# A change to a kernel

A Trainium2 kernel in raw Bass. Each change is traced through the code before it is run; then its result is given, and at the end why.

## The inputs

The reference program's inputs, by name, type and shape:

~~~text
L0_attn_x: float32 [16, 512, 128]
L0_attn_W_in: float32 [128, 512]
L0_attn_b_in: float32 [512]
L0_attn_conv_w: float32 [256, 1, 4]
L0_attn_conv_b: float32 [256]
L0_attn_W_x: float32 [256, 32]
L0_attn_b_x: float32 [32]
L0_attn_W_dt: float32 [256, 256]
L0_attn_b_dt: float32 [256]
L0_attn_A_log: float32 [256, 16]
L0_attn_D: float32 [256]
L0_attn_W_out: float32 [256, 128]
L0_attn_b_out: float32 [128]
L0_ffn_router_w: float32 [8, 128]
L0_ffn_w1: float32 [8, 128, 512]
L0_ffn_b1: float32 [8, 512]
L0_ffn_w2: float32 [8, 512, 128]
L0_ffn_b2: float32 [8, 128]
L1_attn_w_kv: float32 [128, 256]
L1_attn_w_q: float32 [64, 128]
L1_attn_b_q: float32 [64]
L1_attn_w_out: float32 [128, 128]
L1_attn_b_out: float32 [128]
L1_ffn_w_gate: int32 [384, 128]
L1_ffn_w_up: int32 [384, 128]
L1_ffn_w_down: int32 [128, 384]
~~~

## The kernel

This version passes the check below. Parts that the changes do not touch are left out, as marked.

~~~python
import concourse.bass as bass
from concourse import mybir
from contextlib import ExitStack
class Steps:
    def __init__(self, sem, names):
        self.sem, self.names, self.per = sem, list(names), len(names)
    def upto(self, group, name):
        return group * self.per + self.names.index(name) + 1
class Group:
    def __init__(self, off, reg=None, stride=2):
        self.off, self.reg, self.stride, self.par = off, reg, stride, off % 2
    def __add__(self, k):
        return Group(self.off + k, self.reg, self.stride)
    def __sub__(self, k):
        return self + -k
    def __mul__(self, k):
        return k * self.off if self.reg is None else self.reg * (self.stride * k) + k * self.off
    __rmul__ = __mul__
    def __floordiv__(self, k):
        return Group(self.off // k, self.reg, self.stride // k)
    def least(self, k):
        return self.off >= k
def prog(nc, P):
# ... lines 24 to 31 left out
    B, L, D = x.shape
    DI = P["L0_attn_W_dt"].shape[0]
    NH = DI // 128
# ... lines 35 to 41 left out
    SEQ = 2
    G = B // SEQ
# ... lines 44 to 48 left out
    KH, KF = HG // 128, FF // 128
# ... lines 50 to 57 left out
    with ctx:
# ... lines 59 to 83 left out
        w_b = sb("w_b", [128, NH, 96])
# ... lines 85 to 166 left out
        b1 = [sb(f"b1{i}", [128, KF]) for i in range(2)]
# ... lines 168 to 233 left out
        PRE_ACT = Steps(sem("pre_act"), ["xh0", "xh1", "xh2", "xh3", "z0", "z1", "z2", "z3", "u0", "u1", "b0", "b1", "cut1",
                                         "dt0", "dt1", "spexp0", "dt2", "dt3", "spexp1", "spln0", "spln1"])
        PRE_PE = Steps(sem("pre_pe"), ["xh0", "xh1", "xh2", "xh3", "z0", "z1", "z2", "z3", "b0", "b1",
                                       "dt0", "dt1", "dt2", "dt3"])
        Z_ACT = Steps(sem("z_act"), ["silu"])
        POST_DVE = Steps(sem("post_dve"), ["yt0", "yt1", "yz0", "yz1", "res0", "res1", "stats", "aggr", "center",
# ... lines 240 to 243 left out
        POST_PE = Steps(sem("post_pe"), ["out0", "out1", "t0", "t1", "logits", "cum"])
# ... lines 245 to 272 left out
        F_DVE = Steps(sem("f_dve"), [f"h{k}" for k in range(KH)] + ["x4"])
        TU = B // BQ * TB
        def run_units(eng, unit, last):
            body = 2 * UE
            for k in range(body):
                unit(Group(k))
            with eng.Fori(0, UNITS // body - 2) as i:
                for k in range(body):
                    unit(Group(body + k, i, body))
            for k in range(UNITS - body, UNITS):
                unit(Group(k))
            last(Group(UNITS))
        A_PLACES = {1: ["t0", "t1", "q0", ""], 2: ["t2 t3", "q1", "r0 r1", "k0 k1"], 3: ["g0 g1", "g2 g3", "v0 v1", "v2"]}
        def run_last(chunk, job, unit, rows_ahead=0):
            for i in range(B // BQ):
                chunk(0, i)
                for name in ["t0", "t1 q0", "t2", "t3"][i].split():
                    job(0, name)
            for j in range(1, 1 + rows_ahead):
                for i in range(B // BQ):
                    chunk(j, i)
            for name in A_JOBS[A_JOBS.index("q1"):]:
                job(0, name)
            def places(t):
                nxt, c = t // BQ + 1, t % BQ
                def row_chunk(i):
                    if rows_ahead < nxt < TB and c < 2:
                        chunk(nxt, 2 * c + i)
                def jobs(place):
                    if nxt < TB and c >= 1:
                        for name in A_PLACES[c][place].split():
                            job(nxt, name)
                return row_chunk, jobs
            for t in range(TU + 2):
                unit(t, *places(t))
        NW = P["n_weights"]
        block = ctx.enter_context(nc.Block())
        def tiles(ap):
# ... lines 311 to 319 stand in the diff
                ("POST", "cum", 0, POST_DVE, "oc")]
        AHEAD = {"POST": -1, "PRE": 1, "NRM": 2, "Z": 0}
        JOB_AT = {(j[0], j[1]): i for i, j in enumerate(JOBS)}
        def bank(stage, name):
            return pJ[JOBS[JOB_AT[stage, name]][2]][:, :]
        def after(eng, period, stage, name):
            at = JOB_AT[stage, name]
            back = [(period, j) for j in JOBS[:at][::-1]] + [(period - 1, j) for j in JOBS[::-1]] + [(period - 2, j) for j in JOBS[::-1]] + [(period - 3, j) for j in JOBS[::-1]]
            for p, j in back:
                q = p + AHEAD[j[0]]
                exists = q.off >= 0 and (p.reg is not None or q.off < G)
                if j[2] == JOBS[at][2] and exists:
                    eng.wait_ge(j[3].sem, j[3].upto(q, j[4]))
# ... lines 333 to 339 stand in the diff
                    if main and (at.reg is not None or 0 <= at.off < G):
                        main(at, (n + lead) % N)
                    for stage, aux in stages:
# ... lines 343 to 348 stand in the diff
                period(Group(2, pair))
                period(Group(3, pair))
            for g in range(G - 2, G + 1):
                period(Group(g))
        @block.sync
        def _(sp):
            sp.dma_start(xres[:, 0:KT, :], tiles(x)[:, 0:KT, :]).then_inc(s_x, 16)
            sp.dma_start(cols[:, :], P["cols"]).then_inc(s_w, 16)
            sp.dma_start(w_in[:, :], P["L0_attn_W_in"]).then_inc(s_w, 16)
            sp.dma_start(w_dt[:, :, :], P["L0_attn_W_dt"].rearrange("(k p) n -> p k n", p=128)).then_inc(s_w, 16)
            for c in range(3):
                sp.dma_start(w_b[:, :, 32 * c:32 * c + N],
                             P["L0_attn_W_x"][:, N:2 * N].rearrange("(k p) n -> p k n", p=128)).then_inc(s_w, 16)
                sp.dma_start(w_b[:, :, 32 * c + N:32 * c + 2 * N],
                             P["L0_attn_W_x"][:, N:2 * N].rearrange("(k p) n -> p k n", p=128)).then_inc(s_w, 16)
            sp.dma_start(w_out[:, :, :], P["L0_attn_W_out"].rearrange("(k p) n -> p k n", p=128)).then_inc(s_w, 16)
            sp.dma_start(biasf, P["bias3"]).then_inc(s_w, 16)
            sp.dma_start(rt_w[:, :], P["router_wT"]).then_inc(s_w, 16)
            with sp.Fori(1, G) as g:
                sp.wait_ge(s_x, 16 * g)
                sp.dma_start(xres[:, bass.ds(g * KT, KT), :], tiles(x)[:, bass.ds(g * KT, KT), :]).then_inc(s_x, 16)
            sp.wait_ge(s_zr, 1)
            for k in range(8):
                sp.dma_start(slots_in[k * (SLOTS // 8):(k + 1) * (SLOTS // 8), :].rearrange("(p r) d -> p (r d)", p=128),
                             zero).then_inc(s_zero, 16)
            sp.wait_ge(m_scan, G * NS)
            sp.wait_ge(m_sum, G * NS)
            def weights(e):
                par = e.par
                if e.least(2):
                    sp.wait_ge(e_add, (e - 1) * UE)
                one = lambda n: P[n][bass.ds(e * 1, 1)]
                sp.dma_start(w1[par][:, :], one("L0_ffn_w1").rearrange("a d f -> d (a f)")).then_inc(s_we[par], 16)
                sp.dma_start(w2[par][:, :, :], one("L0_ffn_w2").rearrange("a (k p) d -> p (a k) d", p=128)).then_inc(s_we[par], 16)
                sp.dma_start(b1[par][:, :], one("b1T").rearrange("a p k -> p (a k)")).then_inc(s_we[par], 16)
                sp.dma_start(b2[par][:, :], one("L0_ffn_b2").to_broadcast([128, D])).then_inc(s_we[par], 16)
            def load(t):
# ... lines 386 to 389 left out
            def unit(t):
                load(t)
                if t.off % UE == 2 and (t.reg is not None or t.off < UNITS - UE):
# ... lines 393 to 407 left out
        def _(pool):
# ... lines 409 to 433 left out
            def nrm_aux(q, slot):
# ... lines 435 to 439 left out
            def pre_aux(q, slot):
                if slot == 6:
                    own = lambda name: pool.wait_ge(PRE_POOL.sem, PRE_POOL.upto(q, name))
                    done = lambda i: i.then_inc(PRE_POOL.sem, 1)
                    bs = Bs[q.par]
                    pool.wait_ge(PRE_ACT.sem, PRE_ACT.upto(q, "cut1"))
                    done(pool.tensor_tensor(Br, Bf, bs[:, :], ALU.add))
                    own("part2")
                    settle(pool)
                    done(pool.tensor_scalar(bs[:, :], Br, c_cut[1][0:96], None, ALU.mult))
                    own("cut2")
                    done(pool.tensor_tensor(Br, Br, bs[:, :], ALU.add))
                    own("part3")
                    settle(pool)
                    done(pool.tensor_copy(bs[:, :], Br))
            def post_aux(q, slot):
                if slot == 5:
                    pool.wait_ge(POST_DVE.sem, POST_DVE.upto(q, "center"))
                    pool.tensor_tensor(rstd2[:, :], veps2[:, :], half, ALU.pow).then_inc(POST_POOL.sem, 1)
                    pool.wait_ge(POST_POOL.sem, POST_POOL.upto(q, "rstd"))
                    pool.tensor_tensor(nmr2[:, :], nmean2[:, :], rstd2[:, :], ALU.mult).then_inc(POST_POOL.sem, 1)
                if slot == 13:
                    pool.wait_ge(POST_DVE.sem, POST_DVE.upto(q, "oh"))
                    if q.least(1):
                        pool.wait_ge(POST_PE.sem, POST_PE.upto(q - 1, "cum"))
                        pool.wait_ge(POST_POOL.sem, POST_POOL.upto(q - 1, f"pre{KT - 1}"))
                    settle(pool)
                    pool.tensor_copy(pre[:, 0, :], pre[:, KT, :]).then_inc(POST_POOL.sem, 1)
                    for k in range(KT):
                        pool.wait_ge(POST_POOL.sem, POST_POOL.upto(q, f"pre{k - 1}" if k else "carry"))
                        pool.tensor_tensor(pre[:, k + 1, :], pre[:, k, :], oh[:, k, :], ALU.add).then_inc(POST_POOL.sem, 1)
                if slot == 15:
                    if not q.least(1):
                        pool.wait_ge(s_zero, 16 * 8)
                    pool.wait_ge(POST_ACT.sem, POST_ACT.upto(q, "norm"))
                    pool.wait_ge(POST_DVE.sem, POST_DVE.upto(q, "sidx"))
                    settle(pool)
                    for k in range(KT):
                        pool.indirect_dma_start(out=slots_in, out_offset=bass.IndirectOffsetOnAxis(ap=sidx[:, k:k + 1], axis=0),
                                                in_=xn2[:, k, :], in_offset=None,
                                                bounds_check=SLOTS - 1, oob_is_err=False).then_inc(s_scat, 16)
            run_groups(pool, None, [("POST", post_aux), ("PRE", pre_aux), ("NRM", nrm_aux)])
# ... lines 482 to 519 left out
                pool.tensor_tensor(nrB[:, :], nmB[:, :], rsB[:, :], ALU.mult).then_inc(B_POOL.sem, 1)
            def last_unit(t, row_chunk, jobs):
                if 1 <= t <= TU:
                    norm_b(t - 1)
                row_chunk(0)
                row_chunk(1)
            gather(0, 0)
            gather(0, 1)
            run_last(chunk, lambda j, name: None, last_unit)
        @block.scalar
        def _(act):
            act.wait_ge(s_w, 16 * NW)
            act.activation(A[:, :], c_alog, ACT.Exp).then_inc(s_A, 1)
            act.wait_ge(s_A, 1)
            act.mul(A[:, :], A[:, :], -1.0)
            for h in range(NH):
                last = act.mul(tapb[:, h:h + 1], c_bin(h), c_cw(h, TAPS - 1))
            last.then_inc(s_A, 1)
            act.wait_ge(s_A, 2)
            act.wait_ge(s_cst, 1)
            act.wait_ge(s_bias, 5)
            def main(g, n):
                for h in range(NH):
                    s = NH * n + h
                    if s == 0:
                        act.wait_ge(PRE_DVE.sem, PRE_DVE.upto(g, "delta1"))
                    if g.least(1) or s >= NA:
                        act.wait_ge(m_scan, g * NS + s - NA + 1)
                    act.activation(dA[s % NA][:, :, 1:L], dl[g.par][:, h, :].rearrange("p (b t) -> p b t", b=SEQ)[:, :, 1:L],
                                   ACT.Exp, scale=A[:, N * h + n:N * h + n + 1]).then_inc(m_exp, 1)
            def nrm_aux(q, slot):
                done = lambda i: i.then_inc(NRM_ACT.sem, 1)
                if slot == 12:
                    act.wait_ge(NRM_POOL.sem, NRM_POOL.upto(q, "nmr"))
                    if q.least(3):
                        act.wait_ge(POST_PE.sem, POST_PE.upto(q - 3, "logits"))
                    for k in range(KT):
                        last = act.activation(xn[:, k, :], xres[:, bass.ds(q * KT + k, 1), :], ACT.Identity,
                                              bias=nmr[:, k:k + 1], scale=rstd[:, k:k + 1])
                    done(last)
                if slot == 13:
                    for c in range(2):
                        act.wait_ge(NRM_PE.sem, NRM_PE.upto(q, f"t{c}"))
                        if q.least(1):
                            act.wait_ge(PRE_PE.sem, PRE_PE.upto(q - 1, "z3"))
                        done(act.copy(xnT[:, c * 512:(c + 1) * 512], bank("NRM", f"t{c}")))
            def z_aux(q, slot):
                if slot == 3:
                    act.wait_ge(PRE_ACT.sem, PRE_ACT.upto(q, "z3"))
                    act.activation(zs[q.par][:, :, :], zs[q.par][:, :, :], ACT.Silu).then_inc(Z_ACT.sem, 1)
            def pre_aux(q, slot):
                par = q.par
                done = lambda i: i.then_inc(PRE_ACT.sem, 1)
                if slot in (0, 1):
                    if slot == 0 and q.least(1):
                        act.wait_ge(PRE_POOL.sem, PRE_POOL.upto(q - 1, "cast3"))
                    for j in (2 * slot, 2 * slot + 1):
                        h, c = j // 2, j % 2
                        act.wait_ge(PRE_PE.sem, PRE_PE.upto(q, f"xh{j}"))
                        act.activation(xhp[:, h, c, PAD:PAD + L], bank("PRE", f"xh{j}"), ACT.Identity, bias=c_bin(h))
                        done(act.activation(acc[:, h, c, :], bank("PRE", f"xh{j}"), ACT.Identity, bias=tapb[:, h:h + 1],
                                            scale=c_cw(h, TAPS - 1)))
                for j in {1: [0], 2: [1, 2], 3: [3]}.get(slot, []):
                    if j == 0 and q.least(2):
                        act.wait_ge(POST_DVE.sem, POST_DVE.upto(q - 2, "yz1"))
                    h, c = j // 2, j % 2
                    act.wait_ge(PRE_PE.sem, PRE_PE.upto(q, f"z{j}"))
                    done(act.activation(zs[par][:, h, c * 512:(c + 1) * 512], bank("PRE", f"z{j}"), ACT.Identity, bias=c_bin(2 + h)))
                if slot == 3:
                    act.wait_ge(PRE_DVE.sem, PRE_DVE.upto(q, f"conv{NH - 1}_{TAPS - 2}"))
                    for h in range(NH):
                        done(act.activation(u[par][:, h, :].rearrange("p (b t) -> p b t", b=SEQ), acc[:, h, :, :],
                                            ACT.Silu, bias=c_cb(h)))
                def b_out(c):
                    act.wait_ge(PRE_PE.sem, PRE_PE.upto(q, f"b{c}"))
                    done(act.activation(Bf[:, c * 512:(c + 1) * 512], bank("PRE", f"b{c}")[0:96, :], ACT.Identity, bias=c_bx[0:96]))
                def dt_out(j):
                    h, c = j // 2, j % 2
                    act.wait_ge(PRE_PE.sem, PRE_PE.upto(q, f"dt{j}"))
                    act.activation(dl[par][:, h, c * 512:(c + 1) * 512], bank("PRE", f"dt{j}"), ACT.Abs, bias=c_bdt(h))
                    done(act.activation(wu[par][:, h, c * 512:(c + 1) * 512], bank("PRE", f"dt{j}"), ACT.Relu, bias=c_bdt(h)))
                def softplus(h, func, scale, bias, wait):
# ... lines 602 to 607 left out
                if slot == 5:
                    b_out(1)
                    act.wait_ge(PRE_ACT.sem, PRE_ACT.upto(q, "b1"))
# ... lines 611 to 627 left out
            def post_aux(q, slot):
                done = lambda i: i.then_inc(POST_ACT.sem, 1)
                if slot == 6:
                    act.wait_ge(POST_POOL.sem, POST_POOL.upto(q, "nmr"))
                    if q.least(1):
                        act.wait_ge(s_scat, 16 * KT * q)
                    for k in range(KT):
                        last = act.activation(xn2[:, k, :], xres[:, bass.ds(q * KT + k, 1), :], ACT.Identity,
                                              bias=nmr2[:, k:k + 1], scale=rstd2[:, k:k + 1])
                    done(last)
                if slot in (8, 9):
                    for c in (slot - 8,):
                        act.wait_ge(POST_PE.sem, POST_PE.upto(q, f"t{c}"))
                        done(act.copy(xn2T[:, c * 512:(c + 1) * 512], bank("POST", f"t{c}")))
                if slot == 12:
                    act.wait_ge(POST_DVE.sem, POST_DVE.upto(q, "lm"))
                    done(act.activation(ex[:, :, :], lm[:, :, :], ACT.Exp))
            run_groups(act, main, [("POST", post_aux), ("PRE", pre_aux), ("Z", z_aux), ("NRM", nrm_aux)], lead=2)
            def unit(t):
                if t.off % UE == 0:
# ... lines 648 to 650 left out
                for k in range(KF):
                    act.wait_ge(e_h, t * KF + k + 1)
                    act.activation(he[t.par][:, k, :], pH[k][:, :], ACT.Gelu,
                                   bias=b1[(t // UE).par][:, k:k + 1]).then_inc(e_gelu, 1)
# ... lines 655 to 661 left out
            def job(j, name):
                kind, n = name[0], int(name[1])
                four = slice(4 * n, 4 * n + 4)
                scale, size = 1.0, 512
                if kind == "t":
                    dst = xnAT[:, four, :].rearrange("p l b -> p (l b)")
                if kind == "g":
                    dst = xnG[:, four, :].rearrange("p l b -> p (l b)")
                if kind == "q":
                    dst = q[j % 2][:, 8 * n:8 * n + 8, :].rearrange("p l c -> p (l c)")
                if kind == "r":
                    dst = qG[:, four, :].rearrange("p g b -> p (g b)")
                if kind == "v":
                    w = min(7 * C8, D - 7 * C8 * n)
                    dst, size = vv[j % 2][:, 7 * C8 * n:7 * C8 * n + w, :].rearrange("p c s -> p (c s)"), w * SL
                if kind == "k":
                    dst = kk[j % 2][:, :, :].rearrange("p (c g) s -> p g c s", c=C8)[:, four, :, :]
                    scale, size = float(DV) ** -0.5, 32 * SL
                act.wait_ge(A_PE.sem, A_PE.upto(j, name))
                if name == "q0" and j >= 2:
                    act.wait_ge(T_DVE.sem, T_DVE.upto(BQ * (j - 1) - 1, "norm"))
                src = pA[A_JOBS.index(name) % 2][:, 0:size]
                if kind == "k":
                    src = src.rearrange("p (g c s) -> p g c s", c=C8, s=SL)
                act.activation(dst, src, ACT.Copy, scale=scale).then_inc(A_ACT.sem, 1)
# ... lines 687 to 723 left out
                    silu(t - 1, 0)
                jobs(2)
                if attn:
                    silu(t - 1, 1)
                jobs(3)
            run_last(chunk, job, last_unit)
        @block.vector
        def _(dve):
            def stats(src, st, m, ve, nm, S, q):
                done = lambda i: i.then_inc(S.sem, 1)
                settle(dve)
                for k in range(KT):
                    last = dve.bn_stats(st[:, k, :], src(k))
                done(last)
                dve.wait_ge(S.sem, S.upto(q, "stats"))
                settle(dve)
                for k in range(KT):
                    last = dve.bn_aggr(m[:, k, :], st[:, k, :])
                done(last)
                dve.wait_ge(S.sem, S.upto(q, "aggr"))
                dve.tensor_scalar(ve[:, :], m[:, :, 1], EPS, None, ALU.add)
                done(dve.tensor_scalar(nm[:, :], m[:, :, 0], -1.0, None, ALU.mult))
            def main(g, n):
                par = g.par
                dve.wait_ge(m_bc, g * N + n + 1)
                if n == 0:
                    dve.wait_ge(PRE_DVE.sem, PRE_DVE.upto(g, "w1"))
                for h in range(NH):
                    if g.least(1) or n:
                        dve.wait_ge(m_scan, g * NS + NH * (n - 1) + h + 1)
                    dve.tensor_tensor(dB[h][:, :], wu[par][:, h, :], pB[:, :], ALU.mult).then_inc(m_mul, 1)
                for h in range(NH):
                    s = NH * n + h
                    dve.wait_ge(m_exp, g * NS + s + 1)
                    dve.wait_ge(m_mul, g * NS + s + 1)
                    if g.least(1) or s >= NB:
                        dve.wait_ge(m_sum, g * NS + s - NB + 1)
# ... lines 761 to 767 stand in the diff
                par = q.par
                done = lambda i: i.then_inc(PRE_DVE.sem, 1)
                if slot in (1, 2):
                    h = slot - 1
                    dve.wait_ge(PRE_ACT.sem, PRE_ACT.upto(q, f"xh{2 * h + 1}"))
                    for k in range(TAPS - 1):
                        if k:
                            dve.wait_ge(PRE_DVE.sem, PRE_DVE.upto(q, f"conv{h}_{k - 1}"))
                        done(dve.scalar_tensor_tensor(out=acc[:, h, :, :], in0=xhp[:, h, :, k:k + L], scalar=c_cw(h, k),
                                                      in1=acc[:, h, :, :], op0=ALU.mult, op1=ALU.add))
                if slot == 13:
                    for h in range(NH):
                        dve.wait_ge(PRE_ACT.sem, PRE_ACT.upto(q, f"spln{h}"))
                        done(dve.tensor_tensor(dl[par][:, h, :], dl[par][:, h, :], wu[par][:, h, :], ALU.add))
                    for h in range(NH):
                        dve.wait_ge(PRE_DVE.sem, PRE_DVE.upto(q, f"delta{h}"))
                        done(dve.tensor_tensor(wu[par][:, h, :], dl[par][:, h, :], u[par][:, h, :], ALU.mult))
            def post_aux(q, slot):
                par = q.par
                done = lambda i: i.then_inc(POST_DVE.sem, 1)
                own = lambda name: dve.wait_ge(POST_DVE.sem, POST_DVE.upto(q, name))
                row = slice(None)
                here = bass.ds(q * KT, KT)
                if slot == 0:
                    dve.wait_ge(m_sum, (q + 1) * NS)
                    if not q.least(1):
                        dve.wait_ge(s_zero, 16 * 8)
                    if q.least(1):
                        dve.wait_ge(POST_PE.sem, POST_PE.upto(q - 1, "out1"))
                    dve.wait_ge(Z_ACT.sem, Z_ACT.upto(q, "silu"))
                    for h in range(NH):
                        done(dve.scalar_tensor_tensor(out=yz[:, h, :], in0=u[par][:, h, :], scalar=c_D(h), in1=pY[h][:, :],
                                                      op0=ALU.mult, op1=ALU.add))
# ... lines 801 to 812 stand in the diff
                bc = lambda t: t[:, :].unsqueeze(2).to_broadcast([128, KT, E])
                if slot == 11:
                    pL = by_expert("logits")
                    dve.wait_ge(POST_PE.sem, POST_PE.upto(q, "logits"))
                    done(dve.tensor_reduce(mx[:, :], pL, AX.X, ALU.max))
                    own("mx")
                    done(dve.tensor_tensor(lm[:, :, :], pL, bc(mx), ALU.subtract))
                if slot == 13:
                    dve.wait_ge(POST_ACT.sem, POST_ACT.upto(q, "ex"))
                    done(dve.tensor_reduce(sm[:, :], ex[:, :, :], AX.X, ALU.add))
                    own("sm")
                    done(dve.reciprocal(pr[:, :], sm[:, :]))
                    own("lm")
                    done(dve.scalar_tensor_tensor(out=sc[:, :, :], in0=ex[:, :, :], scalar=1.0,
                                                  in1=w8[:, :].unsqueeze(1).to_broadcast([128, KT, E]),
                                                  op0=ALU.is_ge, op1=ALU.mult))
                    own("eq")
                    done(dve.tensor_reduce(ms[:, :], sc[:, :, :], AX.X, ALU.max))
                    own("ms")
                    done(dve.tensor_tensor(oh[:, :, :], sc[:, :, :], bc(ms), ALU.is_equal))
                if slot == 15:
                    dve.wait_ge(POST_PE.sem, POST_PE.upto(q, "cum"))
                    done(dve.tensor_tensor(oc[:, :, :], oh[:, :, :], by_expert("cum"), ALU.mult))
                    own("oc")
                    done(dve.tensor_reduce(rank[:, :], oc[:, :, :], AX.X, ALU.add))
                    done(dve.tensor_scalar(base[:, :], ms[:, :], float(-CAP), float(E * CAP - 1), ALU.mult, ALU.add))
                    own("base")
                    done(dve.tensor_scalar(kept[:, :], rank[:, :], float(CAP), None, ALU.is_le))
                    done(dve.tensor_scalar(lost[:, :], rank[:, :], float(CAP), float(SLOTS), ALU.is_gt, ALU.mult))
                    done(dve.tensor_tensor(srow[:, :], base[:, :], rank[:, :], ALU.add))
                    own("srow")
                    if q.least(1):
                        dve.wait_ge(s_scat, 16 * KT * q)
                    done(dve.tensor_tensor(sidx[:, :], srow[:, :], lost[:, :], ALU.add))
                    done(dve.scalar_tensor_tensor(out=grow[:, :], in0=rank[:, :], scalar=float(CAP), in1=base[:, :],
                                                  op0=ALU.min, op1=ALU.add))
                    own("grow")
                    done(dve.tensor_copy(gidx[:, here], grow[:, :]))
# ... lines 851 to 862 left out
            run_groups(dve, main, [("PRE", pre_aux), ("POST", post_aux), ("NRM", nrm_aux)])
# ... lines 864 to 880 left out
            def unit_last(t):
                if t.least(UNITS - 1) and t.reg is None:
# ... lines 883 to 984 left out
                if t < TU:
                    scores(t)
                if t >= 3:
                    x4(t - 3)
                if 1 <= t <= TU:
                    x3(t - 1)
                if t >= 2:
                    hidden(t - 2, 0)
                row_chunk(0)
                for l in range(BQ):
                    if t < TU:
                        weigh(t, l)
                    if t >= 2 and l + 1 < KH:
                        hidden(t - 2, l + 1)
                    if l == 1:
                        row_chunk(1)
                if t == TU + 1:
                    x4(t - 2)
            run_last(chunk, lambda j, name: None, last_unit)
        @block.tensor
        def _(pe):
            pe.wait_ge(s_w, 16 * NW)
            pe.wait_ge(s_sel, 3)
            pe.wait_ge(s_bias, 5)
            def bcast(g, n):
                if g.least(1) or n:
                    pe.wait_ge(m_mul, g * NS + NH * n)
                if n == 0:
                    pe.wait_ge(PRE_POOL.sem, PRE_POOL.upto(g, "cast3"))
                for c in range(2):
                    last = pe.matmul(pB[:, c * 512:(c + 1) * 512], sel[:, n, :], Bs[g.par][:, c * 512:(c + 1) * 512],
                                     start=True, stop=True)
                last.then_inc(m_bc, 1)
            def main(g, n):
                if n == 0 and not g.least(1):
                    bcast(g, 0)
                if n + 1 < N:
# ... lines 1022 to 1027 stand in the diff
                    s = NH * n + h
                    pe.wait_ge(m_scan, g * NS + s + 1)
                    for c in range(2):
                        last = pe.matmul(pY[h][:, c * 512:(c + 1) * 512], ident[:, :], hs[s % NB][:, c * 512:(c + 1) * 512],
                                         start=(n == 0), stop=(n == N - 1))
                    last.then_inc(m_sum, 1)
            def job(q, stage, name, emit):
                after(pe, q - AHEAD[stage], stage, name)
                emit(bank(stage, name)).then_inc({"NRM": NRM_PE, "PRE": PRE_PE, "POST": POST_PE}[stage].sem, 1)
            def transposed(src, c):
                def emit(out):
                    for k in range(4):
                        last = pe.transpose(out[:, k * 128:(k + 1) * 128], src[:, 4 * c + k, :], ident[:, :])
                    return last
                return emit
            def projected(w, src, c, rows=128):
                def emit(out):
                    for k in range(len(w)):
                        last = pe.matmul(out[0:rows, :], w[k], src[k][:, c * 512:(c + 1) * 512],
                                         start=(k == 0), stop=(k == len(w) - 1))
                    return last
                return emit
            def nrm_aux(q, slot):
                if slot == 12:
                    pe.wait_ge(NRM_ACT.sem, NRM_ACT.upto(q, "norm"))
                    for c in range(2):
                        job(q, "NRM", f"t{c}", transposed(xn, c))
            def pre_aux(q, slot):
                us = [u[q.par][:, k, :] for k in range(NH)]
                if slot == 0:
                    pe.wait_ge(NRM_ACT.sem, NRM_ACT.upto(q, "t1"))
                    for j in range(4):
                        h, c = j // 2, j % 2
                        job(q, "PRE", f"xh{j}", projected([w_in[:, h * 128:(h + 1) * 128]], [xnT[:, :]], c))
# ... lines 1062 to 1077 stand in the diff
                            pe.matmul(out.rearrange("p (k d) -> p k d", d=D), ones3[:, :], three(0, D, 4), start=True, stop=False)
                            for k in range(4):
                                o = out[:, k * 128:(k + 1) * 128]
                                for h in range(NH):
                                    last = pe.matmul(o, yz[:, h, (4 * c + k) * 128:(4 * c + k + 1) * 128], w_out[:, h, :],
                                                     start=False, stop=(k == 3 and h == NH - 1))
                            return last
                        job(q, "POST", f"out{c}", emit)
                if slot in (7, 8):
                    pe.wait_ge(POST_ACT.sem, POST_ACT.upto(q, "norm"))
                    for c in (slot - 7,):
                        job(q, "POST", f"t{c}", transposed(xn2, c))
                if slot == 10:
                    pe.wait_ge(POST_ACT.sem, POST_ACT.upto(q, "t1"))
                    def emit(out):
                        for k in range(KT):
                            last = pe.matmul(out[:, k * E:(k + 1) * E], xn2T[:, k * 128:(k + 1) * 128], rt_w[:, :], start=True, stop=True)
                        return last
                    job(q, "POST", "logits", emit)
                if slot == 14:
                    pe.wait_ge(POST_DVE.sem, POST_DVE.upto(q, "oh"))
                    pe.wait_ge(POST_POOL.sem, POST_POOL.upto(q, f"pre{KT - 1}"))
                    def emit(out):
                        pe.matmul(out[:, 0:KT * E], tri[:, :], oh[:, :, :].rearrange("p k e -> p (k e)"), start=True, stop=False)
# ... lines 1102 to 1108 stand in the diff
                up(t)
                turn(t + 1)
                if t.least(1):
                    down(t - 1)
            def turn(t):
                pe.wait_ge(s_xe[t.par], (t // 2 + 1) * 16)
                if t.least(2):
                    pe.wait_ge(e_xT, (t - 1) * 1)
                for k in range(4):
                    last = pe.transpose(pT[t.par][:, k * 128:(k + 1) * 128], xe[t.par][:, k, :], ident[:, :])
                last.then_inc(e_T, 1)
            def up(t):
                par = (t // UE).par
                pe.wait_ge(e_xT, (t + 1) * 1)
                if t.off % UE == 0:
                    pe.wait_ge(s_we[par], (t // UE // 2 + 1) * 64)
                for k in range(KF):
                    if t.least(1):
                        pe.wait_ge(e_gelu, (t - 1) * KF + k + 1)
                    pe.matmul(pH[k][:, :], w1[par][:, k * 128:(k + 1) * 128], xeT[t.par][:, :], start=True, stop=True).then_inc(e_h, 1)
            def down(t):
                par = (t // UE).par
                pe.wait_ge(e_gelu, (t + 1) * KF)
                if t.least(2):
                    pe.wait_ge(e_add, (t - 1) * 1)
                for i in range(4):
                    for k in range(KF):
                        last = pe.matmul(pE[t.par][:, i * 128:(i + 1) * 128], he[t.par][:, k, i * 128:(i + 1) * 128], w2[par][:, k, :],
                                         start=(k == 0), stop=(k == KF - 1))
                last.then_inc(e_y, 1)
            def unit_last(t):
                if t.least(UNITS - 1) and t.reg is None:
                    up(t)
                    down(t - 1)
                else:
                    unit(t)
            run_units(pe, unit_last, lambda t: down(t - 1))
            pe.wait_ge(s_w3, 16 * 7)
            pe.wait_ge(s_wk, 1)
            def job(j, name):
                i, kind, n = A_JOBS.index(name), name[0], int(name[1])
                o = pA[i % 2]
                if kind == "t":
                    pe.wait_ge(A_NRM.sem, A_NRM.upto(j, f"norm{n}"))
                if i >= 2:
                    pe.wait_ge(A_ACT.sem, A_ACT.upto(j, A_JOBS[i - 2]))
                elif j >= 1:
                    pe.wait_ge(A_ACT.sem, A_ACT.upto(j - 1, A_JOBS[-1]))
                if kind == "t":
                    for m in range(4):
                        last = pe.transpose(o[:, m * 128:(m + 1) * 128], xnA[:, 4 * n + m, :], ident[:, :])
                if kind == "g":
                    for m in range(4):
                        last = pe.transpose(o[:, m * 128:(m + 1) * 128],
                                            xnA[:, :, :].rearrange("p l (c g) -> p g (l c)", c=C8)[:, 4 * n + m, :], ident[:, :])
                if kind == "q":
                    pe.wait_ge(A_ACT.sem, A_ACT.upto(j, f"t{2 * n + 1}"))
                    pe.matmul(o[:, :].rearrange("p (m c) -> p m c", c=QD), ones3[:, :], three(2 * D, QD, 8), start=True, stop=False)
                    for m in range(8):
                        last = pe.matmul(o[:, m * QD:(m + 1) * QD], xnAT[:, 8 * n + m, :], wq[:, :], start=False, stop=(m == 7))
                if kind == "v":
                    if n == 0:
                        pe.wait_ge(A_ACT.sem, A_ACT.upto(j, "g3"))
                    for m in range(min(7, D // C8 - 7 * n)):
                        last = pe.matmul(o[:, m * C8 * SL:(m + 1) * C8 * SL], xnG[:, 7 * n + m, :],
                                         wk[:, :, :].rearrange("p c s -> p (c s)"), start=True, stop=True)
                if kind == "r":
                    if n == 0:
                        pe.wait_ge(A_ACT.sem, A_ACT.upto(j, "q1"))
                    for m in range(4):
                        last = pe.transpose(o[:, m * 128:(m + 1) * 128],
                                            q[j % 2][:, :, :].rearrange("p l (c g) -> p g (l c)", c=C8)[:, 4 * n + m, :], ident[:, :])
                if kind == "k":
                    pe.wait_ge(A_ACT.sem, A_ACT.upto(j, "r1"))
                    for m in range(4):
                        last = pe.matmul(o[:, m * C8 * SL:(m + 1) * C8 * SL], qG[:, 4 * n + m, :],
                                         wk[:, :, :].rearrange("p c s -> p (c s)"), start=True, stop=True)
                last.then_inc(A_PE.sem, 1)
# ... lines 1187 to 1252 left out
            run_last(lambda j, i: None, job, last_unit)
# ... lines 1254 to 1287 left out
~~~

## The check

Each version is built for the chip and then run in the instruction-level simulator with its race detector on. The run must end, and the outputs must be finite and agree with the reference within bounds. A version can fail by a data race, a semaphore race, a deadlock, NaN or inf, wrong values, a read of memory that it has not written, or a refusal by the build. The simulator fills memory that was never written with NaN and refuses most reads of bytes that still belong to an earlier tile.

## Change 1, to the kernel above

~~~diff
--- before.py
+++ after.py
@@ -311,9 +311,9 @@
             return ap.rearrange("b (j p) d -> p (b j) d", p=128)
         pre_job = lambda name, at: ("PRE", name, at, PRE_ACT, name)
         JOBS = [pre_job("xh0", 0), pre_job("xh1", 1), pre_job("xh2", 0), pre_job("xh3", 1),
-                ("POST", "out0", 0, POST_DVE, "res0"), pre_job("z0", 1),
-                ("POST", "out1", 0, POST_DVE, "res1"), pre_job("z1", 1), pre_job("z2", 1), pre_job("z3", 1),
-                pre_job("b0", 1), pre_job("b1", 0), pre_job("dt0", 1),
+                ("POST", "out0", 0, POST_DVE, "res0"), pre_job("z0", 1), pre_job("z1", 1), pre_job("z2", 1),
+                ("POST", "out1", 1, POST_DVE, "res1"), pre_job("z3", 0),
+                pre_job("b0", 0), pre_job("b1", 1), pre_job("dt0", 1),
                 ("POST", "t0", 0, POST_ACT, "t0"), ("POST", "t1", 0, POST_ACT, "t1"), pre_job("dt1", 1),
                 ("POST", "logits", 0, POST_DVE, "lm"), pre_job("dt2", 1), pre_job("dt3", 1),
                 ("NRM", "t0", 0, NRM_ACT, "t0"), ("NRM", "t1", 1, NRM_ACT, "t1"),
@@ -333,7 +333,7 @@
                     return
         def settle(eng):
             eng.sem_inc(s_passed, 1)
-        def run_groups(eng, main, stages, lead=0):
+        def run_groups(eng, main, stages, lead=0, tail=None):
             def period(g):
                 for n in range(N):
                     at = g + (n + lead) // N
@@ -343,6 +343,8 @@
                         q = g + AHEAD[stage]
                         if q.off >= 0 and (q.reg is not None or q.off < G):
                             aux(q, n)
+                    if tail and (g.reg is not None or 0 <= g.off < G):
+                        tail(g, n)
             for g in range(-2, 2):
                 period(Group(g))
             with eng.Fori(0, (G - 4) // 2) as pair:
@@ -761,7 +763,7 @@
                     dve.tensor_tensor_scan(hs[s % NB][:, :], dA[s % NA][:, :, :].rearrange("p b t -> p (b t)"), dB[h][:, :], 0.0,
                                            ALU.mult, ALU.add).then_inc(m_scan, 1)
             def nrm_aux(q, slot):
-                if slot == 10:
+                if slot == 9:
                     dve.wait_ge(s_x, 16 * (q + 1))
                     stats(lambda k: xres[:, bass.ds(q * KT + k, 1), :], stat, mv, veps, nmean, NRM_DVE, q)
             def pre_aux(q, slot):
@@ -801,12 +803,12 @@
                     for h in range(NH):
                         own(f"yt{h}")
                         done(dve.tensor_tensor(yz[:, h, :], yz[:, h, :], zs[par][:, h, :], ALU.mult))
-                if slot in (1, 2):
-                    for c in (slot - 1,):
+                if slot in (2, 3):
+                    for c in (slot - 2,):
                         dve.wait_ge(POST_PE.sem, POST_PE.upto(q, f"out{c}"))
                         xs = xres[:, bass.ds(q * KT + 4 * c, 4), :]
                         done(dve.tensor_tensor(xs, xs, bank("POST", f"out{c}").rearrange("p (k d) -> p k d", d=D), ALU.add))
-                if slot == 3:
+                if slot == 4:
                     own("res1")
                     stats(lambda k: xres[:, bass.ds(q * KT + k, 1), :], stat2, mv2, veps2, nmean2, POST_DVE, q)
                 by_expert = lambda name: bank("POST", name)[:, 0:KT * E].rearrange("p (k e) -> p k e", e=E)
@@ -1022,6 +1024,7 @@
                     bcast(g, n + 1)
                 elif g.reg is not None or g.off + 1 < G:
                     bcast(g + 1, 0)
+            def sums(g, n):
                 for h in range(NH):
                     if n == 0 and g.least(1):
                         pe.wait_ge(POST_DVE.sem, POST_DVE.upto(g - 1, f"yt{h}"))
@@ -1062,16 +1065,16 @@
                 for j in {1: [0], 2: [1, 2], 3: [3]}.get(slot, []):
                     h, c = j // 2, j % 2
                     job(q, "PRE", f"z{j}", projected([w_in[:, DI + h * 128:DI + (h + 1) * 128]], [xnT[:, :]], c))
-                if slot in (3, 4):
-                    if slot == 3:
+                if slot in (4, 5):
+                    if slot == 4:
                         pe.wait_ge(PRE_ACT.sem, PRE_ACT.upto(q, "u1"))
-                    job(q, "PRE", f"b{slot - 3}", projected([w_b[:, k, :] for k in range(NH)], us, slot - 3, 96))
+                    job(q, "PRE", f"b{slot - 4}", projected([w_b[:, k, :] for k in range(NH)], us, slot - 4, 96))
                 if slot in (6, 9, 10, 11):
                     j = max(slot - 8, 0)
                     h, c = j // 2, j % 2
                     job(q, "PRE", f"dt{j}", projected([w_dt[:, k, h * 128:(h + 1) * 128] for k in range(NH)], us, c))
-            def post_aux(q, slot):
-                if slot in (1, 2):
+            def post_aux(q, slot, late=0):
+                if slot in (1, 2) and slot - 1 == late:
                     pe.wait_ge(POST_DVE.sem, POST_DVE.upto(q, "yz1"))
                     for c in (slot - 1,):
                         def emit(out):
@@ -1102,7 +1105,10 @@
                         return pe.matmul(out[:, 0:KT * E], ones[:, :], pre[:, 0:KT, :].rearrange("p k e -> p (k e)"),
                                          start=False, stop=True)
                     job(q, "POST", "cum", emit)
-            run_groups(pe, main, [("POST", post_aux), ("PRE", pre_aux), ("NRM", nrm_aux)])
+            def out_late(q, slot):
+                if slot == 2:
+                    post_aux(q, slot, 1)
+            run_groups(pe, main, [("POST", post_aux), ("PRE", pre_aux), ("NRM", nrm_aux)], tail=sums)
             def unit(t):
                 if not t.least(1):
                     turn(t)
~~~

### Trace

1. Hunks in order.
- JOBS: bank order becomes out0 on 0, z0, z1, z2 on 1, out1 on 1, z3 and b0 on 0, b1 and dt0 on 1. It touches the `pJ` banks and the waits made by `after`.
- `run_groups`: new parameter `tail=None`.
- `period`: `tail(g, n)` runs after the aux stages, for 0 <= g.off < G or a register group.
- DVE `nrm_aux`: stats move from slot 10 to slot 9 (`stat`, `mv`, `veps`, `nmean`).
- DVE `post_aux`: residual adds move from slots 1, 2 to 2, 3; `stats` moves from slot 3 to 4.
- PE `main`: the pY loop becomes a function `sums(g, n)`.
- PE `pre_aux`: b0, b1 move from slots 3, 4 to 4, 5.
- PE `post_aux`: gains `late=0` and the test `slot - 1 == late`.
- PE: new function `out_late`; `run_groups` is called with `tail=sums`.

2. JOBS against the issue order on PE. Within a slot the order is main, POST, PRE, NRM, tail. Slot 0 issues xh0 to xh3; slot 1 out0 then z0; slot 2 z1, z2; slot 3 z3; slot 4 b0; slot 5 b1; slot 6 dt0; slots 7 and 8 POST t0, t1; slot 9 dt1; slot 10 logits then dt2; slot 11 dt3; slot 12 the NRM transposes; slot 14 cum. The list agrees if out1 is issued after z2 in slot 2 and before z3. Whether it is issued there is taken up in step 6.

3. Bank reuse in `after`, which waits on the closest earlier job of the same bank that exists.
- z0 on bank 1 finds xh3, z1 finds z0, z2 finds z1. ACT evacuates z0 in its slot 1 and z1, z2 in its slot 2, so these waits can be met.
- z3 on bank 0 passes out1 (bank 1) and finds out0, so it waits for `res0`. b0 finds z3 and waits for PRE_ACT `z3`.
- b1 on bank 1 passes b0 and z3 and finds out1, so it waits for POST_DVE `res1` when that POST group exists; otherwise it finds z2.
- POST t0 on bank 0 finds b0. In a period with PRE but without POST, NRM t0 on bank 0 also reaches b0.
Each wait names the evacuating step of the previous user, so a PSUM bank conflict from the new numbers does not appear. The Trainium skill's PSUM page warns that two engines in one bank and quadrant collide even on different columns; these waits are per bank, which is what it asks for.

4. The tail. Does moving `sums` behind the aux stages make a cycle? For period g, out0 in slot 1 waits for `yz1`, which DVE makes in slot 0 after `m_sum >= (q + 1) * NS`. With q = g - 1 that counts sums of group g - 1, whose last ones were issued in slot 15 of the previous period. They lie earlier in the PE queue, so this closes. `bcast(g, n + 1)` still stands before the aux work, so DVE's `m_bc` in slot n + 1 is not held by PE aux of slot n + 1. The new b0 place waits for PRE_ACT `u1`, from ACT slot 3, which waits for the convolutions in DVE slots 1 and 2. This closes too.

5. Periods -2, -1 and 0. `AHEAD["POST"]` is -1, so POST has q = -3, -2, -1 and is skipped. PRE has q = -1, 0, 1 and NRM q = 0, 1, 2. In these periods `tail` runs only for g = 0, as `main` does. Stats in DVE slot 9 wait on `s_x >= 16 * (q + 1)`, and their consumers wait on the same counters. Parts of NRM on Pool and of `b_out(0)` on ACT are left out; no printed line here loses a producer.

6. Who issues out1? The guard is now `if slot in (1, 2) and slot - 1 == late:`. The stage list is `[("POST", post_aux), ("PRE", pre_aux), ("NRM", nrm_aux)]`, and `run_groups` calls `aux(q, n)` with two arguments, so `late` stays 0.
- Slot 1: 1 - 1 == 0 holds, c = 0, out0 is issued.
- Slot 2: 2 - 1 == 0 is false, nothing is issued.
`post_aux(q, slot, 1)` is written only inside `out_late`. Is `out_late` in the stages or reached from `tail`? The stage list does not hold it, and `tail=sums` calls only `sums`, whose body is the pY matmuls. The definition and the call stand side by side in the diff with no gap. So out1 is never issued on PE.

7. Values in period 1, the first with POST, q = 0. `POST_PE` is `["out0", "out1", "t0", "t1", "logits", "cum"]`, so upto(0, "out0") = 1 and upto(0, "out1") = 2. PE issues out0 in slot 1 and the semaphore reaches 1.
- DVE slot 2, c = 0, waits for 1 and makes `res0`.
- DVE slot 3, c = 1, executes `dve.wait_ge(POST_PE.sem, POST_PE.upto(q, f"out{c}"))`, a wait for 2.
Could another job raise the counter to 2? The next POST job on PE is t0 in slot 7, after `pe.wait_ge(POST_ACT.sem, POST_ACT.upto(q, "norm"))`. ACT's norm waits for POST_POOL `nmr`; Pool waits for POST_DVE `center`; that follows `stats` in DVE slot 4, behind `own("res1")` and behind the blocked wait. The substitute increment therefore needs the wait it would release.

8. Where PE stops. DVE is held in slot 3 of period 1, after its main(1, 3). With NH = 2, `sums(1, 4)` first asks for `m_scan >= NS + 9`, while DVE has reached at most NS + 8. PE stands there at the latest, in slot 4. Had it got further, b1 in slot 5 would wait for `res1`, which is equally unreachable. ACT and Pool then run out of inputs as well. No schedule avoids this.

9. Could another failure be met first? Before period 1 slot 3, step 3 gives waits for every changed bank and step 5 shows POST absent. out0 keeps its `yz1` wait and DVE reads that bank only after out0's increment. No changed operand has a new dtype, shape or partition, and an unused Python function emits no instruction for the build to refuse. Nothing printed supports an earlier race.

10. Weighing. The bank reorder and the deferred sums hold together as printed. The certain fault is that out1's matmuls and their `POST_PE` increment have disappeared, because `out_late` is defined and never passed on. The forecast is that Vector waits for POST_PE at 2 in period 1 with the counter at 1, PE then starves on `m_scan`, and the run stops as a deadlock.

Verdict before the run: it deadlocks (chance of passing: 2 in 100).

### Result

The version deadlocked.

~~~text
DeadlockException: Deadlock detected!
simulate(): machine quiescent with 17 timeline(s) still parked — deadlock:
  core 0 I-1559: parked on SemWait { wait: SyncWait { sync_type: semaphore, id: 118, ant_name: Some("pre_pe"), wait_mode: sem_ge_imm, wait_value: Some(37), wait_reg: None }, receive_overhead_ns: 8 }
  core 0 I-361: parked on SemWait { wait: SyncWait { sync_type: semaphore, id: 120, ant_name: Some("post_dve"), wait_mode: sem_ge_imm, wait_value: Some(9), wait_reg: None }, receive_overhead_ns: 35 }
  core 0 I-3924: parked on SemWait { wait: SyncWait { sync_type: semaphore, id: 123, ant_name: Some("post_pe"), wait_mode: sem_ge_imm, wait_value: Some(2), wait_reg: None }, receive_overhead_ns: 7 }
[cut]
~~~

## Trying a fix

Step 6 found it: `out_late` is never passed on. `post_pe` at 2 is `out1` of group 0 and `post_dve` at 9 is its `center`; `pre_pe` at 37 is 2 * 14 + 9, `b0` of group 2, which PE never issues. A repair must run `out_late` behind `pre_aux`. The message is cut.

~~~diff
--- before.py
+++ after.py
@@ -1109,5 +1109,5 @@
                 if slot == 2:
                     post_aux(q, slot, 1)
-            run_groups(pe, main, [("POST", post_aux), ("PRE", pre_aux), ("NRM", nrm_aux)], tail=sums)
+            run_groups(pe, main, [("POST", post_aux), ("PRE", pre_aux), ("POST", out_late), ("NRM", nrm_aux)], tail=sums)
             def unit(t):
                 if not t.least(1):
~~~

Slot 2 now issues z1, z2, out1, the order in JOBS. `out1` waits for `z2`, which ACT evacuates in its slot 2, and raises POST_PE to 2 for DVE slot 3; `b1` then gets `res1`. The new risk is that `sums` stands behind one more PE wait, so the `hs` and `dA` rings, whose sizes are left out, must hold enough stages. DVE slot 2 needs only sums of earlier slots if NB is at least 2, so a pass is likely. Chance of passing: 88 in 100.

The patched version passed the check.

The run confirms that `out1` was the missing job. The patched version was not run on a chip. The patch cures the fault: the stage list now reaches `out_late`, while the `late` guard and every wait stay, and nothing of the change is given up. Behind `("NRM", nrm_aux)` would do as well, since `nrm_aux` acts only in slot 12. The sizes NA and NB stay unprinted, and no run tested `tail=sums` or the new bank order alone.

## Why change 1 failed

The rule comes from the code: Vector's wait for `out1` needs an increment that one call alone emits. Before the change `post_aux` stood in the stage list and served both slots 1 and 2. The new test left slot 2 to a second caller that was not listed.

A chip would hang too; the Trainium skill's page on debugging hangs lists unsatisfiable semaphore waits as a cause (not run).

The trace in hindsight. The forecast was right, and steps 6 and 7 decided it. False is step 10's "PE then starves on `m_scan`", which rests on step 8's choice of `sums(1, 4)`. PE meets `bcast(1, 5)` first, in slot 4's main, with `m_mul` needed at NS + 10 and at most NS + 8; `sums` comes only after that slot's aux work. The `pre_pe` line agrees, since b0 of group 2 would otherwise be issued before `sums(1, 4)`. Step 5 left `b_out(0)` and part of the Pool work open. The deferred sums of step 4 and the new bank order ran past the old stop in the patched version, which passed with both in place.

To carry over. When a change guards one job of a shared function by a new default argument, check that the call supplying the other value is registered, and count the increments its consumer waits for.
